# A change to a kernel

A Trainium2 kernel in raw Bass for eight cores. Each change is traced through the code before it is run; then its result is given, and at the end why.

## The inputs

From the reference program:

~~~python
kernel_name = 'mk_prb_d1_jaxref_1024_c22093'
def setup_inputs(seed: int = 0):
    np.random.seed(seed)
    _w = jnp.asarray
    def _L0_attn_setup():
        import jax, jax.numpy as jnp
        import numpy as np
        BSZ, T, DM, N = (8, 4096, 1024, 64)
        LN_EPS = 1e-05
        key = jax.random.key(seed)
        ks = jax.random.split(key, 7)
        return {'x': jax.random.normal(ks[0], (BSZ, T, DM), jnp.float32), 'log_A': jax.random.normal(ks[1], (DM, N), jnp.float32) * 0.01 - 4.0, 'B_param': jax.random.normal(ks[2], (DM, N), jnp.float32) * 0.01, 'C_param': jax.random.normal(ks[3], (DM, N), jnp.float32) * 0.01, 'D_param': jnp.ones((DM,), jnp.float32), 'log_dt': jax.random.normal(ks[4], (DM,), jnp.float32) * 0.01 - 4.0, 'ln_gamma': jnp.ones((DM,), jnp.float32), 'ln_beta': jnp.zeros((DM,), jnp.float32), 'W_out': jax.random.normal(ks[5], (DM, DM), jnp.float32) / np.sqrt(DM).astype(np.float32), 'b_out': jnp.zeros((DM,), jnp.float32)}
    _L0_attn_in = _L0_attn_setup()
    def _L0_ffn_setup():
        import jax, jax.numpy as jnp
        import numpy as np
        EMB = 1024
        FF = 4 * EMB
        def _ternary(w):
            scale = jnp.maximum(jnp.mean(jnp.abs(w)), 1e-08)
            w_t = jnp.clip(jnp.round(w / scale), -1.0, 1.0)
            return w + jax.lax.stop_gradient(w_t - w)
        key = jax.random.key(seed)
        kx, k1, k2, kb1, kb2 = jax.random.split(key, 5)
        x = jax.random.normal(kx, (4, 2048, EMB), dtype=jnp.float32)
        lim1 = 1.0 / np.sqrt(EMB)
        lim2 = 1.0 / np.sqrt(FF)
        W1 = jax.random.uniform(k1, (FF, EMB), jnp.float32, -lim1, lim1)
        b1 = jax.random.uniform(kb1, (FF,), jnp.float32, -lim1, lim1)
        W2 = jax.random.uniform(k2, (EMB, FF), jnp.float32, -lim2, lim2)
        b2 = jax.random.uniform(kb2, (EMB,), jnp.float32, -lim2, lim2)
        return {'x': x, 'W1': W1, 'b1': b1, 'W2': W2, 'b2': b2}
    _L0_ffn_in = _L0_ffn_setup()
    _d = {
        "L0_attn_x": _L0_attn_in["x"],
        "L0_attn_log_A": _L0_attn_in["log_A"],
        "L0_attn_B_param": _L0_attn_in["B_param"],
        "L0_attn_C_param": _L0_attn_in["C_param"],
        "L0_attn_D_param": _L0_attn_in["D_param"],
        "L0_attn_log_dt": _L0_attn_in["log_dt"],
        "L0_attn_ln_gamma": _L0_attn_in["ln_gamma"],
        "L0_attn_ln_beta": _L0_attn_in["ln_beta"],
        "L0_attn_W_out": _L0_attn_in["W_out"],
        "L0_attn_b_out": _L0_attn_in["b_out"],
        "L0_ffn_W1": _L0_ffn_in["W1"],
        "L0_ffn_b1": _L0_ffn_in["b1"],
        "L0_ffn_W2": _L0_ffn_in["W2"],
        "L0_ffn_b2": _L0_ffn_in["b2"],
    }
    _x0 = _d["L0_attn_x"]
    _d["L0_attn_x"] = jax.random.normal(jax.random.fold_in(jax.random.key(seed), 1), (8, 2048, 1024), dtype=_x0.dtype)
    del _x0
    return _d
~~~

## The kernel

This version passes the check below. Parts that the changes do not touch are left out, as marked.

~~~python
import math
import numpy as np
from contextlib import ExitStack
import concourse.bass as bass
import concourse.mybir as mybir
from concourse.bass_utils import run_bass_kernel_spmd
F32 = mybir.dt.float32
BF16 = mybir.dt.bfloat16
FP8 = mybir.dt.float8e4
U8 = mybir.dt.uint8
U32 = mybir.dt.uint32
AF = mybir.ActivationFunctionType
ALU = mybir.AluOpType
AX = mybir.AxisListType
T, D, NS, L, M, FF = 2048, 1024, 64, 128, 16, 4096
NU = 4
KX = 5
NKX = KX + 1
PAIRS = [(k, j) for k in range(NKX) for j in range(k + 1)]
NR = len(PAIRS)
NV = NR + NKX + 1
RW = 64
LAM0 = math.exp(-8.0)
TSn = 2048.0
EPS = 1e-5
NB, BT, NF, NP = 4, 512, 32, 16
ONE8, MINUS8 = 56.0, 184.0
NRES = 7
W1_ORDER = [7, 8, 9, 0, 10, 11, 1, 12, 13, 2, 14, 3, 4, 15, 5, 6]
W1_RANK = {p: i for i, p in enumerate(W1_ORDER)}
STREAM_SLOT = {7: 2, 8: 1, 9: 0, 10: 2, 11: 1, 12: 0, 13: 1, 14: 0, 15: 0}
STREAM_PREV = {10: 7, 11: 8, 12: 9, 13: 11, 14: 12, 15: 14}
STREAM_USE = {p: sum(1 for q in STREAM_SLOT if q < p and STREAM_SLOT[q] == STREAM_SLOT[p])
              for p in STREAM_SLOT}
NMR = 2 * NKX
CW = NU * 32 + (NKX - NU) * 64
RWID = 3 * 512 + 2 * 128
K_ORDER = [NU] + list(range(NU))
BC_ORDER = [NU] + list(range(NU))
NK = NU + 1
GROUPS = [[c] for c in range(4)] + [[c, c + 1] for c in range(4, M, 2)]
GROUP_OF = {c: g for g, cs in enumerate(GROUPS) for c in cs}
CUTS = [slice(0, 512), slice(512, 1024)]
LAST_CUTS = [slice(0, 512), slice(512, 768), slice(768, 1024)]
W2_ORDER = list(range(3, NP)) + [0, 1, 2]
def _bf16_pairs(a):
    bits = (np.ascontiguousarray(a, dtype=np.float32).view(np.uint32) >> 16).astype(np.uint16)
    return np.ascontiguousarray(bits).view(np.float32)
# ... lines 49 to 84 left out
def build_nc():
    nc = bass.Bass("TRN2", target_bir_lowering=False)
    def din(name, shape):
        return nc.dram_tensor(name, shape, F32, kind="ExternalInput")
# ... lines 89 to 104 left out
    out_t = nc.dram_tensor("out", [T, D], F32, kind="ExternalOutput")
    scr_yw = nc.dram_tensor("scr_yw", [T, D], F32)
    scr_t = nc.dram_tensor("scr_t", [128, 1], F32)
    cur = [16512]
    def place(size):
        at = cur[0]
        cur[0] = at + (size + 31) // 32 * 32
        assert cur[0] <= 229344, cur[0]
        return at
    def at(name, cols, dt, offset):
        return nc.alloc_sbuf_tensor_at(name, [128, cols], dt, offset=offset)
# ... lines 116 to 149 left out
    Va = [at(f"Va{i}", 8 * RW, BF16, a_H1 + 28672 + 1024 * i) for i in range(2)]
    S = at("S", 8 * NR, F32, a_H1 + 30720)
# ... lines 152 to 155 left out
    PF = at("PF", (NU + 1) * 128, F32, a_H2 + 28672)
    wv = [at("wv0", M * 128, BF16, a_H2 + 24576), at("wv1", M * 128, BF16, a_R)]
    PP = [at(f"PP{i}", (NU + 1) * 128, BF16, a_R + 4096 + 1280 * i) for i in range(2)]
# ... lines 159 to 184 left out
    cID = cIDf[:, :].bitcast(BF16)
    def small(name, cols, dt=F32):
        return at(name, cols, dt, place(cols * (2 if dt == BF16 else 4)))
    cst = small("cst", 4)
    bns = small("bns", M * 12)
    mv = small("mv", 2 * M)
    sd = small("sd", M)
    rstd = small("rstd", M)
    vt1 = small("vt1", M)
    y2 = small("y2", M)
    sd2 = small("sd2", M)
    rstd2 = small("rstd2", M)
    sa = small("sa", M)
    sb = small("sb", M)
    par = small("pars", NF + 24)
    b1s = par[:, 0:NF]
    gam8, bet8, D8 = (par[:, NF + 8 * i:NF + 8 * i + 8] for i in range(3))
    ab1 = small("ab1", NP)
    ab2 = small("ab2", NP)
    tot = small("tot", 4)
    thr = small("thr", 8)
    onesf = small("onesf", 128)
    dump = small("dump", 2)
# ... lines 208 to 210 left out
    pX = nc.alloc_psum_tensor("pX", [128, 1024], F32)
    pQ = nc.alloc_psum_tensor("pQ", [128, 1024], F32)
    pY = nc.alloc_psum_tensor("pY", [128, 1024], F32)
    pW = nc.alloc_psum_tensor("pW", [128, 1024], F32)
# ... lines 215 to 222 left out
    def sem(name):
        return st.enter_context(nc.semaphore(name))
    def out_psum(e, n, cs):
        return ptile[0][:, 0:256] if n == 2 else ptile[e % 4][:, cs]
    def bc_row(t, off, n=128, width=D):
        return bass.AP(t, off, [[0, n], [1, width]])
    with st:
# ... lines 230 to 266 left out
        s_gm = sem("s_gm")
        s_mrow = sem("s_mrow")
        s_mev = sem("s_mev")
        s_mom = sem("s_mom")
        s_var = sem("s_var")
        s_sq1 = sem("s_sq1")
        s_rs = sem("s_rs")
        s_rs2 = sem("s_rs2")
        s_PP = sem("s_PP")
        s_sq2 = sem("s_sq2")
        s_xn = sem("s_xn")
        s_T = sem("s_T")
        s_xTev = sem("s_xTev")
# ... lines 280 to 300 left out
        with nc.Block() as blk:
            @blk.sync
            def _(sy):
# ... lines 304 to 306 left out
                sy.wait_ge(d_abc, 16)
                def load_x(c):
                    sy.dma_start(gx[c][:, :],
                                 x_in.ap()[c * 128:(c + 1) * 128, :]).then_inc(d_x[c], 16)
                def load_wo(q):
                    sy.dma_start(wos[q][:, :], wo_in.ap()[q, :, :]).then_inc(d_wo[q], 16)
                def load_w1_sum(p):
# ... lines 314 to 325 left out
                    else:
# ... lines 327 to 331 left out
                        sy.dma_start(rw[sl][:, :], src).then_inc(d_rw[sl], 16)
                load_x(0)
                sy.dma_start(PF[:, :], cP_in.ap()).then_inc(d_PF, 16)
                sy.dma_start(cQ[:, :], cQ_in.ap()).then_inc(d_tab, 16)
                load_x(1)
                load_wo(0)
                load_wo(1)
                load_wo(2)
                load_x(2)
                load_wo(3)
                load_x(3)
                for n in range(NP):
                    load_w1_sum(W1_ORDER[n])
# ... lines 345 to 360 left out
                def load_w2_sum(i):
                    if i < 4:
                        sy.wait_ge(s_q1, 3 + i + 1)
                    else:
                        sy.wait_ge(s_ab2, i - 3)
                    sy.dma_start(kr[i % 4][:, :],
                                 w2_in.ap()[W2_ORDER[i], :, :]).then_inc(d_kr[i % 4], 16)
# ... lines 368 to 392 left out
                def load_xy(e):
                    sl = slice(e * 128, (e + 1) * 128)
                    if e >= 2:
                        sy.wait_ge(s_ep, e - 1)
                    else:
                        sy.wait_ge(s_q2, NP)
                    sy.dma_start(xr[e % 2][:, :], x_in.ap()[sl, :]).then_inc(d_xr[e % 2], 16)
                    sy.dma_start(yr[e % 2][:, :], scr_yw.ap()[sl, :]).then_inc(d_yr[e % 2], 16)
# ... lines 401 to 408 left out
                for i, cs in enumerate(LAST_CUTS):
                    sy.wait_ge(s_ep, M + i)
                    sy.dma_start(out_t.ap()[(M - 1) * 128:M * 128, cs],
                                 osb[1][:, cs]).then_inc(d_out[1], 16)
                sy.wait_ge(d_out[0], 16 * 8)
                sy.wait_ge(d_out[1], 16 * (7 + len(LAST_CUTS)))
            @blk.gpsimd
            def _(gp):
                gp.memset(Va[0][:, :], 0.0)
                gp.memset(Va[1][:, :], 0.0).then_inc(s_zero, 1)
                gp.memset(wv[0][:, :], 0.0)
                gp.memset(wv[1][:, :], 0.0).then_inc(s_zero, 1)
                gp.wait_ge(s_zero, 2)
                gp.dma_start(wv[0][0:NV, :], cWE_in.ap()).then_inc(d_we, 16)
                gp.dma_start(wv[1][RW:RW + NV, :], cWE_in.ap()).then_inc(d_we, 16)
                def load_x(c):
                    gp.wait_ge(s_xn, c - 3)
                    gp.dma_start(gx[c % 4][:, :],
                                 x_in.ap()[c * 128:(c + 1) * 128, :]).then_inc(d_xl[c % 4], 16)
                def store_yw(i):
                    gp.wait_ge(s_yWev, i + 1)
                    gp.dma_start(scr_yw.ap()[i * 128:(i + 1) * 128, :],
                                 yws[i % 2][:, :]).then_inc(d_yw[i % 2], 16)
                load_x(4)
                load_x(5)
                load_x(6)
                store_yw(0)
                load_x(7)
                store_yw(1)
                load_x(8)
                store_yw(2)
                load_x(9)
                load_x(10)
                store_yw(3)
                load_x(11)
                for i in range(4, M):
                    if i + 8 < M:
                        load_x(i + 8)
                    store_yw(i)
            @blk.scalar
            def _(ac):
                ac.wait_ge(s_cst, 1)
                ac.activation(dump[:, 0:1], cst[:, 0:1], AF.Exp)
                ac.dma_start(sel8f[0:2 * NU, :], cS_in.ap()).then_inc(d_sel, 16)
                ac.dma_start(gh[0:2 * NU, :], gh_in.ap()).then_inc(d_gh, 16)
# ... lines 454 to 457 left out
                ac.activation(dte[:, :], pY[:, 0:512], AF.Exp).then_inc(s_exp, 1)
                ac.wait_ge(d_lA, 16)
                ac.activation(lA[:, :], lA[:, :], AF.Exp).then_inc(s_exp, 1)
                ac.activation(dump[:, 1:2], cst[:, 0:1], AF.Sqrt, bias=cst[:, 2:3])
                mv3 = mv.ap().rearrange("p (c two) -> p c two", two=2)
                def gm_evict(i):
                    k = BC_ORDER[i]
                    ac.wait_ge(s_bc, i + 1)
                    ac.activation(gm[k][:, :], pB[i][:, :], AF.Copy, bias=0.0,
                                  scale=1.0).then_inc(s_gm, 1)
                def cast_wo(q):
                    ac.wait_ge(d_wo[q], 16)
                    ac.activation(woT[:, q * 2048:(q + 1) * 2048], wos[q][:, :], AF.Copy, bias=0.0,
                                  scale=1.0).then_inc(s_woa, 1)
                def sqrt1(g):
                    cs = slice(GROUPS[g][0], GROUPS[g][-1] + 1)
                    ac.wait_ge(s_var, g + 1)
                    ac.activation(sd.ap().unsqueeze(2)[:, cs, :], mv3[:, cs, 1:2], AF.Sqrt,
                                  bias=cst[:, 2:3]).then_inc(s_sq1, 1)
                def sqrt2(g):
                    cs = slice(GROUPS[g][0], GROUPS[g][-1] + 1)
                    ac.wait_ge(s_rs, g + 1)
                    ac.activation(sd2[:, cs], y2[:, cs], AF.Sqrt,
                                  bias=cst[:, 2:3]).then_inc(s_sq2, 1)
                def normalise(c):
                    ac.wait_ge(s_rs, GROUP_OF[c] + 1)
                    if c >= 4:
                        ac.wait_ge(s_Q, c - 3)
                        ac.wait_ge(s_u, NK * (c - 3))
                    ac.activation(xn[c % 4][:, :], gx[c % 4][:, :], AF.Identity,
                                  bias=sb[:, c:c + 1],
                                  scale=rstd[:, c:c + 1]).then_inc(s_xn, 1)
                def scale_PP(c):
                    if c == 1:
                        ac.wait_ge(d_PF, 16)
                    ac.wait_ge(s_rs2, GROUP_OF[c] + 1)
                    if c >= 2:
                        ac.wait_ge(s_ssm, c - 1)
                    ac.activation(PP[c % 2][:, :], PF[:, :], AF.Copy, bias=0.0,
                                  scale=rstd2[:, c:c + 1]).then_inc(s_PP, 1)
                def xT_evict(c):
                    ac.wait_ge(s_T, c + 1)
                    if c == 8:
                        ac.wait_ge(s_ab1, W1_RANK[10] + 1)
                    if c == 12:
                        ac.wait_ge(s_ab1, W1_RANK[13] + 1)
                    ac.activation(xT[:, c * 1024:(c + 1) * 1024], xbank[c % 2],
                                  AF.Copy, bias=0.0, scale=1.0).then_inc(s_xTev, 1)
                def VT_evict(c):
                    ac.wait_ge(s_vtr, c + 1)
                    if c >= 2:
                        ac.wait_ge(s_ssm, c - 1)
                    ac.activation(VTs[c % 2][:, :], vbank[:, 0:512], AF.Copy,
                                  bias=0.0, scale=1.0).then_inc(s_vt, 1)
                def abs1(n):
                    p = W1_ORDER[n]
                    if p >= NRES:
                        sl = STREAM_SLOT[p]
                        ac.wait_ge(d_rw[sl], 16 * (STREAM_USE[p] + 1))
                        src = dst = rw[sl]
                    else:
                        if p < 3:
                            ac.wait_ge(d_res1[p], 16)
                            src = res1[p]
                        else:
                            ac.wait_ge(d_kr[p - 3], 16)
                            src = kr[p - 3]
                        ac.wait_ge(s_ab1, n)
                        dst = junk
                    ac.activation(dst[:, :], src[:, :], AF.Abs,
                                  accum_out=ab1[:, n:n + 1]).then_inc(s_ab1, 1)
                def yT_evict(i):
                    ac.wait_ge(s_ssm, i + 1)
                    if i >= 2:
                        ac.wait_ge(s_wout, i - 1)
                    ac.activation(yT[i % 2][:, :], pS[i][:, :], AF.Copy,
                                  bias=0.0, scale=1.0).then_inc(s_yTev, 1)
                def yW_evict(i):
                    ac.wait_ge(s_wout, i + 1)
                    if i >= 2:
                        ac.wait_ge(d_yw[i % 2], 16 * (i // 2))
                    ac.activation(yws[i % 2][:, :], pO[i][:, :], AF.Copy,
                                  bias=0.0, scale=1.0).then_inc(s_yWev, 1)
                gm_evict(0)
                sqrt1(0)
                gm_evict(1)
                gm_evict(2)
                sqrt2(0)
                gm_evict(3)
                gm_evict(4)
                ac.activation(mrow[0:32, :], pQ[0:32, 512:1024], AF.Copy, bias=0.0,
                              scale=1.0).then_inc(s_mev, 1)
                cast_wo(0)
                xT_evict(0)
                sqrt1(1)
                ac.wait_ge(s_mrow, 2)
                ac.activation(mrow[32:64, :], pQ[32:64, 0:512], AF.Copy, bias=0.0,
                              scale=1.0).then_inc(s_mev, 1)
                sqrt2(1)
                normalise(1)
                scale_PP(1)
                VT_evict(0)
                xT_evict(1)
                cast_wo(1)
                yT_evict(0)
                VT_evict(1)
                sqrt1(2)
                yT_evict(1)
                sqrt2(2)
                normalise(2)
                scale_PP(2)
                sqrt1(3)
                VT_evict(2)
                yW_evict(0)
                xT_evict(2)
                sqrt2(3)
                normalise(3)
                scale_PP(3)
                yW_evict(1)
                yT_evict(2)
                xT_evict(3)
                VT_evict(3)
                abs1(0)
                yT_evict(3)
                sqrt1(4)
                normalise(4)
                sqrt2(4)
                yW_evict(2)
                xT_evict(4)
                normalise(5)
                VT_evict(4)
                abs1(1)
                yT_evict(4)
                xT_evict(5)
                sqrt1(5)
                normalise(6)
                sqrt2(5)
                VT_evict(5)
                abs1(2)
                yW_evict(3)
                xT_evict(6)
                normalise(7)
                abs1(3)
                sqrt1(6)
                for c in range(5, M):
                    yT_evict(c)
                    if c + 2 < M:
                        xT_evict(c + 2)
                    if c + 1 < M:
                        VT_evict(c + 1)
                    if c + 3 < M:
                        normalise(c + 3)
                    if c % 2 == 1 and c + 3 < M:
                        sqrt2(GROUP_OF[c + 3])
                    if c < M - 1:
                        abs1(c - 1)
                    if c >= M - 2:
                        abs1(c)
                    if c % 2 == 0 and c + 4 < M:
                        sqrt1(GROUP_OF[c + 4])
                    yW_evict(c - 1)
                yW_evict(M - 1)
                def gelu(b, f):
                    n = b * NF + f
                    ac.wait_ge(s_mm1, n + 1)
                    ac.activation(h[b][:, f * BT:(f + 1) * BT], pA[n % 8], AF.Gelu,
                                  bias=b1s[:, f:f + 1]).then_inc(s_gelu, 1)
                def abs2(i):
                    ac.wait_ge(d_kr[i % 4], 16 * (i // 4 + 2))
                    if i < 13:
                        dst = kr[i % 4]
                    else:
                        ac.wait_ge(s_ab2, i)
                        dst = junk
                    ac.activation(dst[:, :], kr[i % 4][:, :], AF.Abs,
                                  accum_out=ab2[:, i:i + 1]).then_inc(s_ab2, 1)
# ... lines 634 to 641 left out
            def _(dv):
# ... lines 643 to 655 left out
                mv3 = mv.ap().rearrange("p (c two) -> p c two", two=2)
                def stats(c):
                    if c < 4:
                        dv.wait_ge(d_x[c], 16)
                    else:
                        dv.wait_ge(d_xl[c % 4], 16 * (c // 4))
                    dv.bn_stats(bns[:, c * 12:c * 12 + 6], gx[c % 4][:, 0:512])
                    dv.bn_stats(bns[:, c * 12 + 6:c * 12 + 12], gx[c % 4][:, 512:1024])
                def aggregate(g):
                    for c in GROUPS[g]:
                        inst = dv.bn_aggr(mv[:, 2 * c:2 * c + 2], bns[:, 12 * c:12 * c + 12])
                    inst.then_inc(s_var, 1)
                def stats_group(g):
                    for c in GROUPS[g]:
                        stats(c)
                    dv.drain()
                    aggregate(g)
                def finish1(g):
                    cs = slice(GROUPS[g][0], GROUPS[g][-1] + 1)
                    dv.wait_ge(s_sq1, g + 1)
                    dv.reciprocal(rstd[:, cs], sd[:, cs])
                    dv.drain()
                    dv.tensor_tensor(vt1.ap().unsqueeze(2)[:, cs, :], mv3[:, cs, 1:2],
                                     rstd.ap().unsqueeze(2)[:, cs, :], ALU.mult)
                    dv.scalar_tensor_tensor(sb.ap().unsqueeze(2)[:, cs, :], mv3[:, cs, 0:1], -1.0,
                                            rstd.ap().unsqueeze(2)[:, cs, :],
                                            ALU.mult, ALU.mult)
                    dv.drain()
                    dv.tensor_tensor(y2[:, cs], vt1[:, cs], rstd[:, cs],
                                     ALU.mult).then_inc(s_rs, 1)
                    dv.tensor_scalar(sa[:, cs], rstd[:, cs], 1.0, None, ALU.add)
                def finish2(g):
                    cs = slice(GROUPS[g][0], GROUPS[g][-1] + 1)
                    dv.wait_ge(s_sq2, g + 1)
                    dv.reciprocal(rstd2[:, cs], sd2[:, cs]).then_inc(s_rs2, 1)
                    dv.drain()
                def cast_wo(q):
                    dv.wait_ge(d_wo[q], 16)
                    dv.tensor_copy(woT[:, q * 2048:(q + 1) * 2048],
                                   wos[q][:, :]).then_inc(s_wod, 1)
                def power(k):
                    dv.tensor_tensor(wk[k][:, :], wk[k - 1][:, :], lG[:, :],
                                     ALU.mult).then_inc(s_w, 1)
                dv.wait_ge(d_rows, 16)
                dv.tensor_tensor(rD[0:2, :], rows[0:2, 512:1024], rows[0:2, 1024:1536],
                                 ALU.mult).then_inc(s_rD, 1)
                dv.wait_ge(s_exp, 1)
                dv.wait_ge(d_abc, 16)
                dv.tensor_tensor(lB, lB, dte[:, :], ALU.mult)
                dv.drain()
                dv.tensor_tensor(wk[0][:, :], lC, lB, ALU.mult).then_inc(s_w, 1)
                dv.wait_ge(s_exp, 2)
                dv.tensor_tensor(lA[:, :], lA[:, :], dte[:, :], ALU.mult)
# ... lines 709 to 718 left out
                dv.wait_ge(d_gh, 16)
                dv.tensor_tensor(mrg[0:2 * NU, :], pQ[0:2 * NU, 512:1024], gh[0:2 * NU, :],
                                 ALU.mult).then_inc(s_mrg, 1)
                dv.drain()
                aggregate(0)
                power(4)
                finish1(0)
                dv.drain()
                dv.tensor_scalar(xn[0][:, :], gx[0][:, :], rstd[:, 0:1], sb[:, 0:1],
                                 ALU.mult, ALU.add).then_inc(s_xn, 1)
                dv.drain()
                v3 = [Va[i].ap().rearrange("p (b r) -> p b r", r=RW) for i in range(2)]
                m3 = mst.ap().rearrange("p (b r) -> p b r", r=NR)
                S3 = S.ap().rearrange("p (b r) -> p b r", r=NR)
                q3 = pQ[:, 0:8 * NR].rearrange("p (b r) -> p b r", r=NR)
                def state_factors():
                    mom = pQ[:, 512:512 + 8 * NKX].rearrange("p (k b) -> p k b", b=8)
                    dv.wait_ge(s_mom, 1)
                    dv.wait_ge(d_par, 16)
                    dv.wait_ge(s_zero, 1)
                    for i in range(2):
                        dv.tensor_tensor(
                            v3[i][:, :, NR:NR + NKX],
                            mom.rearrange("p k b -> p b k"),
                            bet8.unsqueeze(2).to_broadcast([128, 8, NKX]), ALU.mult)
                        dv.tensor_tensor(v3[i][:, :, NR + NKX:NR + NKX + 1],
                                         D8.unsqueeze(2), bet8.unsqueeze(2), ALU.mult)
                    for k in range(NKX):
                        r0 = k * (k + 1) // 2
                        inst = dv.tensor_tensor(
                            m3[:, :, r0:r0 + k + 1],
                            mom[:, k, :].unsqueeze(2).to_broadcast([128, 8, k + 1]),
                            gam8.unsqueeze(2).to_broadcast([128, 8, k + 1]), ALU.mult)
                    inst.then_inc(s_vm, 1)
                def scale_tables(c):
                    if c == GROUPS[GROUP_OF[c]][0]:
                        finish2(GROUP_OF[c])
                    if c == 0:
                        dv.wait_ge(d_PF, 16)
                        dv.wait_ge(d_tab, 16)
                    if c == 0 or c >= 4:
                        dv.tensor_scalar(PP[c % 2][:, :], PF[:, :], rstd2[:, c:c + 1], None,
                                         ALU.mult)
                    dv.tensor_scalar(cQs[c % 2][:, :], cQ[:, c * NR:(c + 1) * NR],
                                     rstd2[:, c:c + 1], None, ALU.mult)
                def product(c, k):
                    return dv.tensor_tensor(u[c % 2][k][:, :], xn[c % 4][:, :], gm[k][:, :],
                                            ALU.mult)
                def make_u(c):
                    dv.wait_ge(s_xn, c + 1)
                    if c >= 2:
                        dv.wait_ge(s_ssm, c - 1)
                    scale_tables(c)
                    for k in K_ORDER:
                        product(c, k).then_inc(s_u, 1)
                def make_V(c):
                    dv.wait_ge(s_Q, c)
                    if c == 1:
                        dv.tensor_copy(S3[:, :, :], q3).then_inc(s_S, 1)
                    else:
                        dv.tensor_tensor(S3[:, :, :], S3[:, :, :], q3, ALU.add).then_inc(s_S, 1)
                    dv.drain()
                    if c >= 2:
                        dv.wait_ge(s_vtr, c - 1)
                    dv.tensor_tensor(v3[c % 2][:, :, 0:NR], S3[:, :, :], m3[:, :, :],
                                     ALU.mult).then_inc(s_vm, 1)
                dv.wait_ge(s_gm, 1)
                product(0, NU)
                scale_tables(0)
                dv.drain().then_inc(s_u, 1)
                for k in range(NU):
                    dv.wait_ge(s_gm, BC_ORDER.index(k) + 1)
                    product(0, k).then_inc(s_u, 1)
                power(5)
                stats_group(1)
                finish1(1)
                cast_wo(2)
                state_factors()
                make_u(1)
                make_V(1)
                cast_wo(3)
                stats_group(2)
                make_V(2)
                finish1(2)
                stats_group(3)
                make_u(2)
                finish1(3)
                make_V(3)
                make_u(3)
                stats_group(4)
                finish1(4)
                make_V(4)
                make_u(4)
                stats_group(5)
                for c in range(4, M):
                    if c == 4:
                        finish1(5)
                    if c % 2 == 1 and c + 3 < M:
                        finish1(GROUP_OF[c + 3])
                    if c + 1 < M:
                        make_V(c + 1)
                        make_u(c + 1)
                    if c % 2 == 0 and c + 4 < M:
                        stats_group(GROUP_OF[c + 4])
                def set_threshold(src, o):
                    dv.tensor_scalar(thr[:, o:o + 1], src, 1.0 / (FF * D), 1e-8,
                                     ALU.mult, ALU.max)
                    dv.drain()
                    dv.tensor_scalar(thr[:, o + 1:o + 2], thr[:, o:o + 1], 0.5, None, ALU.mult)
                    dv.tensor_scalar(thr[:, o + 2:o + 3], thr[:, o:o + 1], -0.5, None, ALU.mult)
                    dv.drain()
                def quant(src, dst8, dstw, p, o, done):
# ... lines 831 to 839 left out
                dv.wait_ge(s_ab1, NP)
                dv.tensor_reduce(tot[:, 0:1], ab1[:, :], AX.X, ALU.add).then_inc(s_tot1, 1)
                dv.wait_ge(s_sc, 1)
                set_threshold(pQ[:, 0:1], 0)
# ... lines 844 to 853 left out
                dv.wait_ge(s_ab2, NP)
                dv.tensor_reduce(tot[:, 1:2], ab2[:, :], AX.X, ALU.add).then_inc(s_tot2, 1)
                dv.wait_ge(d_tb, 16)
                dv.tensor_reduce(tot[:, 2:3], tb[:, :], AX.X, ALU.add)
# ... lines 858 to 889 left out
            def _(te):
                def bc_pair(ps, k):
                    for hf in range(2):
                        r = 2 * k + hf
                        inst = te.matmul(ps[:, hf * 512:(hf + 1) * 512],
                                         sel8[0:2 * NU, r * 128:(r + 1) * 128], mrg[0:2 * NU, :],
                                         start=True, stop=True)
                    inst.then_inc(s_bc, 1)
                def transpose_x(c):
                    te.wait_ge(s_xn, c + 1)
                    if c >= 2:
                        te.wait_ge(s_xTev, c - 1)
                    for b in range(8):
                        inst = te.transpose(xbank[c % 2][:, b * 128:(b + 1) * 128],
                                            xn[c % 4][:, b * 128:(b + 1) * 128], cID[:, :])
                    inst.then_inc(s_T, 1)
                def chunk_Q(c):
                    te.wait_ge(s_u, NK * c + 1)
                    if c >= 1:
                        te.wait_ge(s_S, c)
                    for b in range(8):
                        inst = te.matmul(pQ[:, b * NR:(b + 1) * NR],
                                         xn[c % 4][:, b * 128:(b + 1) * 128], cQs[c % 2][:, :],
                                         start=True, stop=True)
                    inst.then_inc(s_Q, 1)
                def transpose_V(c):
                    te.wait_ge(s_vm, c + 1)
                    if c >= 1:
                        te.wait_ge(s_vt, c)
                    for i in range(4):
                        inst = te.transpose(vbank[:, i * 128:(i + 1) * 128],
                                            Va[c % 2][:, i * 128:(i + 1) * 128], cID[:, :])
                    inst.then_inc(s_vtr, 1)
                def ssm_local(c):
                    if c == 0:
                        te.wait_ge(s_gm, 3)
                    elif c == 1:
                        te.wait_ge(s_gm, NK)
                    else:
                        te.wait_ge(s_yTev, c)
                    if 1 <= c < 4:
                        te.wait_ge(s_PP, c)
                    for n, k in enumerate(K_ORDER):
                        te.wait_ge(s_u, NK * c + n + 1)
                        for b in range(8):
                            bs = slice(b * 128, (b + 1) * 128)
                            te.matmul(pS[c][:, bs], u[c % 2][k][:, bs],
                                      PP[c % 2][:, k * 128:(k + 1) * 128],
                                      start=(n == 0 and b % 4 == 0), stop=False)
                def ssm_state(c):
                    te.wait_ge(s_vt, c + 1)
                    for b in range(8):
                        inst = te.matmul(pS[c][:, b * 128:(b + 1) * 128],
                                         VTs[c % 2][:, (b // 2) * 128:(b // 2 + 1) * 128],
                                         wv[b % 2][:, c * 128:(c + 1) * 128],
                                         start=False, stop=(b % 4 == 3))
                    inst.then_inc(s_ssm, 1)
                def wout(i):
                    te.wait_ge(s_yTev, i + 1)
                    if i == M - 1:
                        te.wait_ge(s_xTev, M)
                    elif i >= 1:
                        te.wait_ge(s_yWev, i)
                    for hf in range(2):
                        if i == 0:
                            te.wait_ge([s_woa, s_wod][hf], 2)
                        for b in range(8):
                            q = hf * 4096 + b * 512
                            inst = te.matmul(pO[i][:, hf * 512:(hf + 1) * 512],
                                             yT[i % 2][:, b * 128:(b + 1) * 128],
                                             woT[:, q:q + 512],
                                             start=(b == 0), stop=(b == 7))
                    inst.then_inc(s_wout, 1)
# ... lines 963 to 970 left out
                inst.then_inc(s_bc, 1)
                def moment(k):
                    te.wait_ge(s_w, k + 1)
                    if k < NU:
                        inst = te.matmul(pQ[0:32, 512:1024], cC[:, k * 32:(k + 1) * 32],
                                         wk[k][:, :], start=(k == 0), stop=(k == NU - 1))
                    else:
                        o = NU * 32 + (k - NU) * 64
                        inst = te.matmul(pQ[0:64, 0:512], cC[:, o:o + 64], wk[k][:, :],
                                         start=(k == NU), stop=(k == NKX - 1))
                    if k in (NU - 1, NKX - 1):
                        inst.then_inc(s_mrow, 1)
                def moment_columns():
                    te.wait_ge(s_mev, 2)
                    te.wait_ge(d_cE, 16)
                    mom = pQ[:, 512:512 + 8 * NKX].rearrange("p (k h j) -> p j k h", h=2, j=4)
                    for j in range(4):
                        inst = te.matmul(mom[:, j, :, :], mrow[0:64, j * 128:(j + 1) * 128],
                                         cE[0:64, :], start=True, stop=True)
                    inst.then_inc(s_mom, 1)
                def keep_clock(n):
                    for _ in range(n):
                        te.matmul(pX[:, 512:640], Va[0][:, 0:128], Va[0][:, 0:128],
                                  start=True, stop=True)
                te.wait_ge(s_zero, 1)
                keep_clock(20)
                te.wait_ge(s_cC, 1)
                for k in range(NU):
                    moment(k)
                te.wait_ge(s_exp, 1)
                te.wait_ge(d_sel, 16)
# ... lines 1002 to 1006 left out
                bc_pair(pB[3], 2)
                te.wait_ge(s_gm, 2)
                bc_pair(pB[4], 3)
                moment(4)
                ssm_local(0)
                te.wait_ge(s_gm, 4)
                te.wait_ge(d_cid, 16)
                transpose_x(0)
                moment(5)
                moment_columns()
                chunk_Q(0)
                transpose_V(0)
                transpose_x(1)
                ssm_local(1)
                te.wait_ge(d_we, 32)
                ssm_state(0)
                chunk_Q(1)
                transpose_V(1)
                ssm_state(1)
                wout(0)
                transpose_V(2)
                transpose_x(2)
                wout(1)
                chunk_Q(2)
                ssm_local(2)
                ssm_state(2)
                transpose_x(3)
                transpose_V(3)
                chunk_Q(3)
                ssm_local(3)
                ssm_state(3)
                wout(2)
                transpose_x(4)
                transpose_V(4)
                chunk_Q(4)
                ssm_local(4)
                ssm_state(4)
                transpose_x(5)
                transpose_V(5)
                wout(3)
                transpose_x(6)
                for c in range(5, M):
                    if c + 1 < M:
                        chunk_Q(c)
                    ssm_local(c)
                    ssm_state(c)
                    if c + 2 < M:
                        transpose_x(c + 2)
                    if c + 1 < M:
                        transpose_V(c + 1)
                    wout(c - 1)
                te.wait_ge(s_S, M - 1)
                te.wait_ge(s_tot1, 1)
                te.matmul(pQ[:, 0:1], onesf[:, :], tot[:, 0:1],
                          start=True, stop=True).then_inc(s_sc, 1)
                wout(M - 1)
                def mm1(b, f):
                    n = b * NF + f
# ... lines 1065 to 1108 left out
def kernel(**inputs):
# ... lines 1110 to 1112 left out
    def halves(a):
        return a.reshape(2, 512, NS).transpose(0, 2, 1).reshape(128, 512)
    def cols(a):
        return a.reshape(8, 128).T
# ... lines 1117 to 1121 left out
    shared = {
# ... lines 1123 to 1128 left out
        "gh": np.ascontiguousarray(np.tile(f["L0_attn_ln_gamma"].reshape(2, 512), (NU, 1))),
# ... lines 1130 to 1153 left out
~~~

## The check

Each version is built for the chip and then run in the instruction-level simulator with its race detector on. The run must end, and the outputs must be finite and agree with the reference within bounds. A version can fail by a data race, a semaphore race, a deadlock, NaN or inf, wrong values, a read of memory that it has not written, or a refusal by the build. The simulator fills memory that was never written with NaN and refuses most reads of bytes that still belong to an earlier tile.

## Change 1, to the kernel above

~~~diff
--- before.py
+++ after.py
@@ -188,11 +188,10 @@
     cst = small("cst", 4)
     bns = small("bns", M * 12)
     mv = small("mv", 2 * M)
-    sd = small("sd", M)
     rstd = small("rstd", M)
     vt1 = small("vt1", M)
     y2 = small("y2", M)
-    sd2 = small("sd2", M)
+    nhalf = small("nhalf", 2)
     rstd2 = small("rstd2", M)
     sa = small("sa", M)
     sb = small("sb", M)
@@ -269,11 +268,9 @@
         s_mev = sem("s_mev")
         s_mom = sem("s_mom")
         s_var = sem("s_var")
-        s_sq1 = sem("s_sq1")
         s_rs = sem("s_rs")
         s_rs2 = sem("s_rs2")
         s_PP = sem("s_PP")
-        s_sq2 = sem("s_sq2")
         s_xn = sem("s_xn")
         s_T = sem("s_T")
         s_xTev = sem("s_xTev")
@@ -335,9 +332,9 @@
                 sy.dma_start(cQ[:, :], cQ_in.ap()).then_inc(d_tab, 16)
                 load_x(1)
                 load_wo(0)
+                load_x(2)
                 load_wo(1)
                 load_wo(2)
-                load_x(2)
                 load_wo(3)
                 load_x(3)
                 for n in range(NP):
@@ -414,6 +411,7 @@
                 sy.wait_ge(d_out[1], 16 * (7 + len(LAST_CUTS)))
             @blk.gpsimd
             def _(gp):
+                gp.memset(nhalf[:, :], -0.5)
                 gp.memset(Va[0][:, :], 0.0)
                 gp.memset(Va[1][:, :], 0.0).then_inc(s_zero, 1)
                 gp.memset(wv[0][:, :], 0.0)
@@ -421,6 +419,31 @@
                 gp.wait_ge(s_zero, 2)
                 gp.dma_start(wv[0][0:NV, :], cWE_in.ap()).then_inc(d_we, 16)
                 gp.dma_start(wv[1][RW:RW + NV, :], cWE_in.ap()).then_inc(d_we, 16)
+                mv3 = mv.ap().rearrange("p (c two) -> p c two", two=2)
+                def finish(g):
+                    gp.wait_ge(s_var, g + 1)
+                    cs = slice(GROUPS[g][0], GROUPS[g][-1] + 1)
+                    var = mv3[:, cs, 1:2]
+                    mean = mv3[:, cs, 0:1]
+                    r = rstd.ap().unsqueeze(2)[:, cs, :]
+                    v1 = vt1.ap().unsqueeze(2)[:, cs, :]
+                    n = len(GROUPS[g])
+                    gp.tensor_scalar(v1, var, EPS, None, ALU.add)
+                    gp.drain()
+                    gp.tensor_tensor(rstd[:, cs], vt1[:, cs], nhalf[:, 0:n], ALU.pow)
+                    gp.drain()
+                    gp.tensor_tensor(sb.ap().unsqueeze(2)[:, cs, :], mean, r, ALU.mult)
+                    gp.tensor_tensor(v1, var, r, ALU.mult)
+                    gp.drain()
+                    gp.tensor_scalar(sb[:, cs], sb[:, cs], -1.0, None, ALU.mult)
+                    gp.drain().then_inc(s_rs, 1)
+                    gp.tensor_tensor(y2[:, cs], vt1[:, cs], rstd[:, cs], ALU.mult)
+                    gp.tensor_scalar(sa[:, cs], rstd[:, cs], 1.0, None, ALU.add)
+                    gp.drain()
+                    gp.tensor_scalar(y2[:, cs], y2[:, cs], EPS, None, ALU.add)
+                    gp.drain()
+                    gp.tensor_tensor(rstd2[:, cs], y2[:, cs], nhalf[:, 0:n], ALU.pow)
+                    gp.drain().then_inc(s_rs2, 1)
                 def load_x(c):
                     gp.wait_ge(s_xn, c - 3)
                     gp.dma_start(gx[c % 4][:, :],
@@ -429,22 +452,29 @@
                     gp.wait_ge(s_yWev, i + 1)
                     gp.dma_start(scr_yw.ap()[i * 128:(i + 1) * 128, :],
                                  yws[i % 2][:, :]).then_inc(d_yw[i % 2], 16)
+                finish(0)
+                finish(1)
                 load_x(4)
                 load_x(5)
+                finish(2)
                 load_x(6)
                 store_yw(0)
+                finish(3)
                 load_x(7)
                 store_yw(1)
+                finish(4)
                 load_x(8)
                 store_yw(2)
                 load_x(9)
+                store_yw(3)
+                finish(GROUP_OF[6])
                 load_x(10)
-                store_yw(3)
-                load_x(11)
-                for i in range(4, M):
-                    if i + 8 < M:
-                        load_x(i + 8)
-                    store_yw(i)
+                for c in range(5, M + 1):
+                    store_yw(c - 1)
+                    if c + 6 < M:
+                        load_x(c + 6)
+                    if c % 2 == 1 and c + 3 < M:
+                        finish(GROUP_OF[c + 3])
             @blk.scalar
             def _(ac):
                 ac.wait_ge(s_cst, 1)
@@ -458,8 +488,6 @@
                 ac.activation(dte[:, :], pY[:, 0:512], AF.Exp).then_inc(s_exp, 1)
                 ac.wait_ge(d_lA, 16)
                 ac.activation(lA[:, :], lA[:, :], AF.Exp).then_inc(s_exp, 1)
-                ac.activation(dump[:, 1:2], cst[:, 0:1], AF.Sqrt, bias=cst[:, 2:3])
-                mv3 = mv.ap().rearrange("p (c two) -> p c two", two=2)
                 def gm_evict(i):
                     k = BC_ORDER[i]
                     ac.wait_ge(s_bc, i + 1)
@@ -469,16 +497,6 @@
                     ac.wait_ge(d_wo[q], 16)
                     ac.activation(woT[:, q * 2048:(q + 1) * 2048], wos[q][:, :], AF.Copy, bias=0.0,
                                   scale=1.0).then_inc(s_woa, 1)
-                def sqrt1(g):
-                    cs = slice(GROUPS[g][0], GROUPS[g][-1] + 1)
-                    ac.wait_ge(s_var, g + 1)
-                    ac.activation(sd.ap().unsqueeze(2)[:, cs, :], mv3[:, cs, 1:2], AF.Sqrt,
-                                  bias=cst[:, 2:3]).then_inc(s_sq1, 1)
-                def sqrt2(g):
-                    cs = slice(GROUPS[g][0], GROUPS[g][-1] + 1)
-                    ac.wait_ge(s_rs, g + 1)
-                    ac.activation(sd2[:, cs], y2[:, cs], AF.Sqrt,
-                                  bias=cst[:, 2:3]).then_inc(s_sq2, 1)
                 def normalise(c):
                     ac.wait_ge(s_rs, GROUP_OF[c] + 1)
                     if c >= 4:
@@ -538,84 +556,56 @@
                         ac.wait_ge(d_yw[i % 2], 16 * (i // 2))
                     ac.activation(yws[i % 2][:, :], pO[i][:, :], AF.Copy,
                                   bias=0.0, scale=1.0).then_inc(s_yWev, 1)
-                gm_evict(0)
-                sqrt1(0)
-                gm_evict(1)
-                gm_evict(2)
-                sqrt2(0)
-                gm_evict(3)
-                gm_evict(4)
+                for i in range(NK):
+                    gm_evict(i)
                 ac.activation(mrow[0:32, :], pQ[0:32, 512:1024], AF.Copy, bias=0.0,
                               scale=1.0).then_inc(s_mev, 1)
-                cast_wo(0)
                 xT_evict(0)
-                sqrt1(1)
                 ac.wait_ge(s_mrow, 2)
                 ac.activation(mrow[32:64, :], pQ[32:64, 0:512], AF.Copy, bias=0.0,
                               scale=1.0).then_inc(s_mev, 1)
-                sqrt2(1)
                 normalise(1)
                 scale_PP(1)
+                cast_wo(0)
                 VT_evict(0)
                 xT_evict(1)
                 cast_wo(1)
                 yT_evict(0)
                 VT_evict(1)
-                sqrt1(2)
+                normalise(2)
                 yT_evict(1)
-                sqrt2(2)
-                normalise(2)
                 scale_PP(2)
-                sqrt1(3)
                 VT_evict(2)
+                xT_evict(2)
                 yW_evict(0)
-                xT_evict(2)
-                sqrt2(3)
                 normalise(3)
                 scale_PP(3)
                 yW_evict(1)
+                abs1(0)
                 yT_evict(2)
+                VT_evict(3)
                 xT_evict(3)
-                VT_evict(3)
-                abs1(0)
                 yT_evict(3)
-                sqrt1(4)
                 normalise(4)
-                sqrt2(4)
+                abs1(1)
                 yW_evict(2)
+                VT_evict(4)
                 xT_evict(4)
                 normalise(5)
-                VT_evict(4)
-                abs1(1)
-                yT_evict(4)
-                xT_evict(5)
-                sqrt1(5)
-                normalise(6)
-                sqrt2(5)
-                VT_evict(5)
-                abs1(2)
-                yW_evict(3)
-                xT_evict(6)
-                normalise(7)
-                abs1(3)
-                sqrt1(6)
-                for c in range(5, M):
+                for c in range(4, M):
                     yT_evict(c)
-                    if c + 2 < M:
-                        xT_evict(c + 2)
                     if c + 1 < M:
                         VT_evict(c + 1)
-                    if c + 3 < M:
-                        normalise(c + 3)
-                    if c % 2 == 1 and c + 3 < M:
-                        sqrt2(GROUP_OF[c + 3])
+                        xT_evict(c + 1)
+                    if c == 4:
+                        abs1(2)
                     if c < M - 1:
                         abs1(c - 1)
                     if c >= M - 2:
                         abs1(c)
-                    if c % 2 == 0 and c + 4 < M:
-                        sqrt1(GROUP_OF[c + 4])
                     yW_evict(c - 1)
+                    if c + 2 < M:
+                        normalise(c + 2)
                 yW_evict(M - 1)
                 def gelu(b, f):
                     n = b * NF + f
@@ -670,25 +660,6 @@
                         stats(c)
                     dv.drain()
                     aggregate(g)
-                def finish1(g):
-                    cs = slice(GROUPS[g][0], GROUPS[g][-1] + 1)
-                    dv.wait_ge(s_sq1, g + 1)
-                    dv.reciprocal(rstd[:, cs], sd[:, cs])
-                    dv.drain()
-                    dv.tensor_tensor(vt1.ap().unsqueeze(2)[:, cs, :], mv3[:, cs, 1:2],
-                                     rstd.ap().unsqueeze(2)[:, cs, :], ALU.mult)
-                    dv.scalar_tensor_tensor(sb.ap().unsqueeze(2)[:, cs, :], mv3[:, cs, 0:1], -1.0,
-                                            rstd.ap().unsqueeze(2)[:, cs, :],
-                                            ALU.mult, ALU.mult)
-                    dv.drain()
-                    dv.tensor_tensor(y2[:, cs], vt1[:, cs], rstd[:, cs],
-                                     ALU.mult).then_inc(s_rs, 1)
-                    dv.tensor_scalar(sa[:, cs], rstd[:, cs], 1.0, None, ALU.add)
-                def finish2(g):
-                    cs = slice(GROUPS[g][0], GROUPS[g][-1] + 1)
-                    dv.wait_ge(s_sq2, g + 1)
-                    dv.reciprocal(rstd2[:, cs], sd2[:, cs]).then_inc(s_rs2, 1)
-                    dv.drain()
                 def cast_wo(q):
                     dv.wait_ge(d_wo[q], 16)
                     dv.tensor_copy(woT[:, q * 2048:(q + 1) * 2048],
@@ -722,8 +693,7 @@
                 dv.drain()
                 aggregate(0)
                 power(4)
-                finish1(0)
-                dv.drain()
+                dv.wait_ge(s_rs, 1)
                 dv.tensor_scalar(xn[0][:, :], gx[0][:, :], rstd[:, 0:1], sb[:, 0:1],
                                  ALU.mult, ALU.add).then_inc(s_xn, 1)
                 dv.drain()
@@ -751,8 +721,7 @@
                             gam8.unsqueeze(2).to_broadcast([128, 8, k + 1]), ALU.mult)
                     inst.then_inc(s_vm, 1)
                 def scale_tables(c):
-                    if c == GROUPS[GROUP_OF[c]][0]:
-                        finish2(GROUP_OF[c])
+                    dv.wait_ge(s_rs2, GROUP_OF[c] + 1)
                     if c == 0:
                         dv.wait_ge(d_PF, 16)
                         dv.wait_ge(d_tab, 16)
@@ -791,35 +760,28 @@
                     product(0, k).then_inc(s_u, 1)
                 power(5)
                 stats_group(1)
-                finish1(1)
-                cast_wo(2)
+                stats(2)
                 state_factors()
                 make_u(1)
                 make_V(1)
+                dv.drain()
+                aggregate(2)
+                make_V(2)
+                cast_wo(2)
                 cast_wo(3)
-                stats_group(2)
-                make_V(2)
-                finish1(2)
+                make_u(2)
                 stats_group(3)
-                make_u(2)
-                finish1(3)
                 make_V(3)
                 make_u(3)
                 stats_group(4)
-                finish1(4)
-                make_V(4)
-                make_u(4)
-                stats_group(5)
-                for c in range(4, M):
-                    if c == 4:
-                        finish1(5)
-                    if c % 2 == 1 and c + 3 < M:
-                        finish1(GROUP_OF[c + 3])
+                for c in range(3, M):
                     if c + 1 < M:
                         make_V(c + 1)
                         make_u(c + 1)
-                    if c % 2 == 0 and c + 4 < M:
-                        stats_group(GROUP_OF[c + 4])
+                    if c == 4:
+                        stats_group(GROUP_OF[6])
+                    if c >= 5 and c % 2 == 1 and c + 3 < M:
+                        stats_group(GROUP_OF[c + 3])
                 def set_threshold(src, o):
                     dv.tensor_scalar(thr[:, o:o + 1], src, 1.0 / (FF * D), 1e-8,
                                      ALU.mult, ALU.max)
@@ -1007,53 +969,46 @@
                 bc_pair(pB[3], 2)
                 te.wait_ge(s_gm, 2)
                 bc_pair(pB[4], 3)
-                moment(4)
+                keep_clock(8)
                 ssm_local(0)
                 te.wait_ge(s_gm, 4)
                 te.wait_ge(d_cid, 16)
                 transpose_x(0)
+                moment(4)
                 moment(5)
                 moment_columns()
                 chunk_Q(0)
+                transpose_x(1)
                 transpose_V(0)
-                transpose_x(1)
                 ssm_local(1)
                 te.wait_ge(d_we, 32)
                 ssm_state(0)
                 chunk_Q(1)
                 transpose_V(1)
                 ssm_state(1)
-                wout(0)
                 transpose_V(2)
                 transpose_x(2)
+                wout(0)
+                chunk_Q(2)
                 wout(1)
-                chunk_Q(2)
                 ssm_local(2)
                 ssm_state(2)
+                transpose_V(3)
                 transpose_x(3)
-                transpose_V(3)
                 chunk_Q(3)
                 ssm_local(3)
                 ssm_state(3)
                 wout(2)
+                transpose_V(4)
                 transpose_x(4)
-                transpose_V(4)
-                chunk_Q(4)
-                ssm_local(4)
-                ssm_state(4)
-                transpose_x(5)
-                transpose_V(5)
-                wout(3)
-                transpose_x(6)
-                for c in range(5, M):
+                for c in range(4, M):
                     if c + 1 < M:
                         chunk_Q(c)
                     ssm_local(c)
                     ssm_state(c)
-                    if c + 2 < M:
-                        transpose_x(c + 2)
                     if c + 1 < M:
                         transpose_V(c + 1)
+                        transpose_x(c + 1)
                     wout(c - 1)
                 te.wait_ge(s_S, M - 1)
                 te.wait_ge(s_tot1, 1)
~~~

### Trace

1. Hunks in order.
   - `sd`, `sd2` go and `nhalf` [128,2] is added. `s_sq1`, `s_sq2` go.
   - sync: `load_x(2)` moves ahead of `load_wo(1)`.
   - gpsimd: a memset of `nhalf`, then `finish(g)`, which writes `rstd`, `vt1`, `sb`, `y2`, `sa`, `rstd2` and increments `s_rs`, `s_rs2`; loads and stores are reordered.
   - scalar: the Sqrt calls go; evictions, casts, `abs1` and `normalise` are reordered.
   - vector: `finish1`/`finish2` go; waits on `s_rs` and `s_rs2` replace them; stats are reordered.
   - tensor: `keep_clock(8)` (bank `pX[:,512:]`) is added before `ssm_local(0)`; `moment(4)` moves after `transpose_x(0)`; wouts and transposes are reordered.

2. `nhalf` and space. `nhalf` is 8 bytes padded to 32, while `sd` and `sd2` gave up 128, so space shrinks. `gp.memset(nhalf[:, :], -0.5)` comes first on gpsimd. Its first reader, in `finish(0)`, comes after `gp.wait_ge(s_zero, 2)`. Does that wait cover the nhalf memset? The Trainium skill says program order is not a barrier between Q7 cores. But core k reads partitions 16k to 16k+15, the same ones it wrote, and `gp.drain()` inside `finish` stands before the first `pow`. Closed.

3. `finish` operands. All are SBUF [128,n] fp32, so the ban on GpSimd touching PSUM is respected. `pow` of var+EPS with -0.5 gives 1/sqrt; `sb` becomes -mean*rstd; `y2` becomes var*rstd² and `rstd2` its inverse square root with EPS. This matches the removed arithmetic. Drains separate each dependent pair. `s_rs` is raised by a drain after `sb` is complete, and `s_rs2` by a drain after `rstd2`.

4. Consumers. `xn[0]` waits `s_rs` 1. `normalise(c)` waits `GROUP_OF[c] + 1`. `scale_tables(c)` waits `s_rs2` for every c, so the vector engine has seen all ten groups by c=15. `scale_PP` keeps its own `s_rs2` wait. Any later reader of `sa` is not printed.

5. Deadlock at the start. gpsimd `finish(1)` needs `s_var` 2 from `stats_group(1)`, which follows `product(0,k)` and `power(5)`. Those need `s_gm`, and `s_rs2` 1 from `finish(0)`, which comes earlier. Scalar reaches `xT_evict(0)` (needs `s_T` 1 from `xn[0]`), then `s_mrow` 2, from `moment(5)`, which needs `power(5)`. `moment_columns` needs `s_mev` 2, given by scalar right after. No cycle.

6. Deadlock for c = 2, 3. `aggregate(2)` gives `s_var` 3 after `make_V(1)`; `finish(2)` follows `load_x(5)`, which needs `s_xn` 2 from `normalise(1)`. `normalise(2)` comes after `VT_evict(1)`, which needs `make_V(1)` only. `wout(0)` needs `s_woa` 2 (both casts precede `yT_evict(0)`) and `s_wod` 2 (casts after `make_V(2)`, which needs `s_Q` 2, from `chunk_Q(1)`, earlier on the PE). `store_yw(0)` stands before `finish(3)`, but `yW_evict(0)` stands before `normalise(3)` on scalar and needs only `wout(0)`. It clears.

7. Middle and last trips. `finish(4)` sits behind `store_yw(1)`, and `yW_evict(1)` precedes `normalise(4)`. `finish(5)` sits behind `store_yw(3)`; `yW_evict(3)` is in the c=4 trip before `normalise(6)`. At gpsimd c=5: `store_yw(4)`, `load_x(11)` needing `s_xn` 8 (`normalise(7)`, scalar trip c=5, after `yW_evict(4)`), then `finish(6)` for chunks 8 and 9, whose stats follow `make_u(6)`; `normalise(8)` comes in scalar trip 6. At c=11, `finish(9)` serves chunks 14 and 15, before `normalise(14)` in trip 12. The last trip, c=16, is `store_yw(15)` alone. No cycle.

8. `moment(4)` moved. It writes `pQ[0:64,0:512]` with `start` and precedes `moment(5)`. `chunk_Q(0)` overwrites that bank only after `moment_columns`' `s_mev` 2. Closed.

9. `keep_clock(8)`. It runs `te.matmul(pX[:, 512:640], Va[0][:, 0:128], ..., start=True, stop=True)`. `Va[0]` is zeros, written under `s_zero` and rewritten by `state_factors` only after `s_mom`, later on the PE: no hazard on the input. What lives in `pX[:,512:640]` then?

10. The `pB` assignment is left out, so it has to be inferred. Each `pB[i]` is 1024 fp32 wide, because `bc_pair` writes `ps[:, 0:512]` and `ps[:, 512:1024]` and `gm_evict` fills a full row. `pX`, `pQ`, `pY`, `pW` at 4 KiB per partition fill the 16 KiB of PSUM. `pQ[0:32,512:1024]` holds moments 0 to 3 until scalar evicts them after `gm_evict(4)`, so `pQ` cannot be a `pB`.

11. The printed sequence is `bc_pair(pB[3], 2)`, `te.wait_ge(s_gm, 2)`, `bc_pair(pB[4], 3)`. With only two evictions known, `pB[4]` cannot overlay `pB[2]` or `pB[3]`. If `pB[3]` overlaid `pB[2]`, a wait of `s_gm` 3 would already have been needed and the later wait of 2 would be empty. So `pB[2]`, `pB[3]`, `pB[4]` occupy three distinct tiles: `pX`, `pY`, `pW` in some order. The later waits fit: `ssm_local(0)` waits `s_gm` 3 and `transpose_x(0)` waits `s_gm` 4 before reusing banks.

12. Hence `pX` holds one of `pB[2]`, `pB[3]`, `pB[4]` when `keep_clock(8)` issues. After `bc_pair(pB[4], 3)` the PE waits on nothing, having seen only `s_gm` 2. The scalar read is `gm[k] <- pB[i]`, i in 2..4, which raises `s_gm` to 3, 4 or 5. Does anything order that read before the PE write? The next waits, `s_gm` 3 and 4, come after `keep_clock`. PE order puts the write after `bc_pair`, but the scalar read is unordered against it.

13. Consequence: an unordered PE write and scalar read of the same bytes and bank. The Trainium skill's PSUM page says such a pair on one bank and quadrant collides. If the write lands first, 128 columns of a `gm` row become zero, finite and wrong. In the original, `keep_clock(20)` ran before any `bc_pair`.

14. The rest holds: no deadlock, no unwritten read, no illegal operand. The added `keep_clock(8)` against `gm_evict` has no ordering on any assignment consistent with the printed waits. The detector should report a race, ahead of any wrong values. The forecast is a data race in `pX`.

Verdict before the run: it fails with a data race (chance of passing: 6 in 100).

### Result

The version failed with a data race.

~~~text
PsumBankConflict: PSUM bank conflict (core 0): PE WRITE(pX) and the earlier Activation READ(pX) both use PSUM bank 1, partitions 0-31, and nothing orders them: the earlier instruction is Activation instruction #12 and engine PE is only synchronized with Activation instructions through #10.
Prior Instruction I-636 : ACT Activation out=[dt.bfloat16@gm2_94_set:[[1024, 128], [1, 1024]]] in=[dt.float32@pX_set:[[1024, 128], [1, 1024]], 0, 1, 0] func=ActivationFunctionType.Copy  update:S[s_gm]++1
Current Instruction I-1990 :  PE Matmult out=[dt.float32@pX_set+512:[[1024, 128], [1, 128]]] in=[dt.bfloat16@Va0_99_set:[[512, 128], [1, 128]], dt.bfloat16@Va0_99_set:[[512, 128], [1, 128]]] start_tensor_calc=True stop_tensor_calc=True tile_size=(128, 128) tile_position=(0, 0) 
~~~

## Trying a fix

Steps 11 and 12 found it: `gm2` makes the read `gm_evict(3)`, so `pB[3]` is `pX`. Activation #12 raises `s_gm` to 4; #10 is `gm_evict(1)`, count 2. `keep_clock(8)` therefore needs `s_gm` 4 before it writes bank 1.

~~~diff
--- before.py
+++ after.py
@@ -970,4 +970,5 @@
                 te.wait_ge(s_gm, 2)
                 bc_pair(pB[4], 3)
+                te.wait_ge(s_gm, 4)
                 keep_clock(8)
                 ssm_local(0)
~~~

The wait orders `gm_evict(3)` before the eight writes, and of the `gm` evictions no later eviction reads `pX`. `bc_pair(pB[3], 2)` is already issued and the scalar evictions run consecutively, so count 4 arrives without anything from the PE after the wait. `ssm_local(0)` already depended on all five evictions through `s_u` 5. The remaining risk is a second fault among the reordered transposes, evictions and Pool work, partly over left-out bank assignments; the printed counts agree. Chance of passing: 86 in 100.

The patched version passed the check.

The run confirms the ordering before `keep_clock(8)` and, in the simulator (not run on a chip), the rest of the change. The patch cures the fault. It gives up the dummy matmuls' overlap with `gm_evict(2)` and `gm_evict(3)`, and `ssm_local(0)` now starts behind `s_gm` 4 instead of 3. "No later eviction reads `pX`" is shown only for the `gm` evictions: the tiles behind `xbank`, `vbank`, `pS` and `pO` are left out.

## Why change 1 failed

The deciding rule is from the Trainium skill's PSUM page: two engines on one bank and quadrant need ordering, here a wait that counts the last scalar read. Before the change, the only printed call, `keep_clock(20)`, stood ahead of the printed `bc_pair` calls. On a chip (not run) an overlap raises `PSUM_COLLISION` and spoils the read, and an earlier write would put zeros into 128 columns of `gm[2]`.

The trace in hindsight. Steps 10 to 12 decided it by inference, since the `pB` list is left out. The message confirmed that `gm_evict(3)` reads `pX` and that the PE had counted only two evictions; that three tiles are distinct stays an inference.

Step 6 is false where it says `VT_evict(1)` "needs `make_V(1)` only". It waits `s_vtr` 2 from `transpose_V(1)`, which waits both `s_vm` 2, from `make_V(1)`, and `s_vt` 1, from `VT_evict(0)`. That eviction is earlier on scalar, so no cycle follows.

The patched version's pass settles, in the simulator, the deadlock doubts of steps 5 to 7 and the `finish` doubts of steps 2 and 3.

To carry over. When a dummy matmul that keeps the PE busy is called at a new point, check which live PSUM tile shares its scratch bank there, and whether every read or write of that bank by another engine, in the quadrants that the matmul writes, is ordered against the matmul, by a wait or by a chain of waits.
